# A change to a kernel

A Trainium2 kernel in raw Bass. Each change is traced through the code before it is run; then its result is given, and at the end why.

## The kernel

This version passes the check below. Parts that the changes do not touch are left out, as marked.

~~~python
from contextlib import ExitStack, contextmanager
import numpy as np
import concourse.bass as bass
from concourse import mybir
F32 = mybir.dt.float32
F16 = mybir.dt.float16
I32 = mybir.dt.int32
ALU = mybir.AluOpType
ACT = mybir.ActivationFunctionType
AX = mybir.AxisListType
RED = bass.bass_isa.ReduceOp
ds = bass.ds
P = 128
D = 256
EPS = 1e-5
CH = 16
GROUP = CH * P
AGW = D + 1
TAB_SCALE = 1024.0
HEADS, NX = 4, 4
HX = HEADS * NX
XSCALE = 1024.0
LO = 512
NJ = LO // P
BC = 8
ROWW = HEADS + HEADS * (1 + NX)
VAL = HEADS * (1 + NX)
LEVEL = 8.0
DEN_SCALE = 4096.0
FULL = 16384.0
BIG = 1e30
HID = 512
class Chain:
    def __init__(self, eng, sem):
        self.eng, self.sem, self.base, self.n = eng, sem, 0, 0
    def link(self, *instructions):
        self.mark(*instructions)
        self.catch()
    def mark(self, *instructions):
        instructions[-1].then_inc(self.sem, 1)
        self.n += 1
    def catch(self):
        self.eng.wait_ge(self.sem, self.base + self.n)
    @contextmanager
    def loop(self, count, steps):
        base, n = self.base, self.n
        with self.eng.Fori(0, count) as i:
            self.base, self.n = i * steps + (base + n), 0
            yield i
            assert self.n == steps, (self.n, steps)
        self.base, self.n = base, n + count * steps
def gnn_moe(nc, x, src, dst, W, b, W_gat, att_src, att_dst, b_gat, ln_g, ln_b, W1, b1, W2, b2, edges, out):
    N = x.shape[0]
    NT = -(-N // P)
    LAST = N - (NT - 1) * P
    NE = src.shape[0]
    NG = -(-NE // GROUP)
    TAIL = NE - (NG - 1) * GROUP
    NA = edges.shape[1]
    NB = NA // (BC * P)
    NHI = -(-N // LO)
    NTP = NHI * NJ
    HIV = NHI * VAL
    NE_X = W1.shape[0]
    PADN = NT * P - 1
    LOB_LEVEL = 16 * (NB // 2 + 1)
    ROWS_LEVEL = 16 * BC * NB // 2
    BT = 7
    assert NT % BT == 0 and NG % 2 == 0 and NB % 2 == 0 and NA % (BC * P) == 0
    NI = NG // 2
    WSTEP = 2 * NE_X * HID // NI
    WIDE = 2 * NE_X * HID - (NI - 1) * WSTEP
    LAG = 1
    BATCHES = ((0, 4), (4, 3))
    table = nc.dram_tensor("ln_table", (NT * P, 2 * D), F16, kind="Internal").ap()
    lo_rows = nc.dram_tensor("lo_rows", (NB + 2, BC * P), F16, kind="Internal").ap()
    atable = nc.dram_tensor("att_table", (NTP * P, ROWW), F32, kind="Internal").ap()
    with ExitStack() as ctx:
        def sb(name, shape, dt, where=ctx):
            return where.enter_context(nc.sbuf_tensor(name, shape, dt))
        def sem(name):
            return ctx.enter_context(nc.semaphore(name))
        X = sb("X", [P, (NT + 1) * D], F32)
        AG = sb("AG", [P, (NT + 1) * AGW], F32)
        identf = sb("identf", [P, P], F32)
        identh = sb("identh", [P, P], F16)
        H = sb("H", [P, NTP, HX], F32)
# ... lines 88 to 103 left out
        s1 = sb("s1", [P, NTP], F32)
# ... lines 105 to 108 left out
        iota_lo = sb("iota_lo", [P, LO], F16)
# ... lines 110 to 112 left out
        WT = sb("WT", [P, 2, D], F32)
        Wg = sb("Wg", [P, 2, HX], F32)
        b_bc = sb("b_bc", [P, D], F32)
# ... lines 116 to 118 left out
        stats = sb("stats", [P, BT, 6], F32)
        mv = sb("mv", [P, BT, 2], F32)
        std = sb("std", [P, BT], F32)
        rstd = sb("rstd", [P, BT], F32)
        shift = sb("shift", [P, BT], F32)
        scratch = nc.sbuf_base
        g1 = ExitStack()
        ring = sb("ring", [P, 2 * CH, 2 * D + 2], F16, g1)
        OH = sb("OH", [P, CH, 2 * P], F16, g1)
        drel_all = sb("drel_all", [P, NG * CH], F32, g1)
        sidx_all = sb("sidx_all", [P, NG * CH], I32, g1)
        drelw = sb("drelw", [P, CH], F32, g1)
        sstage = sb("sstage", [P, 2 * CH], I32, g1)
        info = sb("info", [1, 4 * NG], I32, g1)
# ... lines 133 to 144 left out
        xnb = sb("xnb", [P, D], F32, g1)
        xT = sb("xT", [P, 2, P], F32, g1)
        dgs = sb("dgs", [P, 4], F32, g1)
        ready = sb("ready", [1, 8, NG // 2 + 2], F32, g1)
        steps_of = sb("steps_of", [1, 2, NG // 2 + 2], I32, g1)
        W_see = sb("W_see", [P, 2, WIDE], F32, g1)
        b1_see = sb("b1_see", [NE_X * HID // P, P], F32, g1)
        wtmp = sb("wtmp", [P, 2], F32, g1)
        g1.close()
        g3 = ExitStack()
        S = sb("S", [P, 2, BC, LO], F16, g3)
        lob = sb("lob", [P, 2, BC * P], F16, g3)
        ST = sb("ST", [P, 2, NJ, BC * P], F16, g3)
        Hm = sb("Hm", [P, BC, HIV], F16, g3)
        M = sb("M", [P, 2, BC, 2 * HIV], F16, g3)
# ... lines 160 to 174 left out
        AS = sb("AS", [P, NTP, HEADS], F32, g3)
        AD = sb("AD", [P, NTP, HEADS], F32, g3)
        ADs = sb("ADs", [P, NTP, HEADS], F32, g3)
        NTB = sb("NTB", [P, NTP, ROWW], F32, g3)
# ... lines 179 to 189 left out
        SF = S[:, :, :, :].rearrange("p a r n -> p (a r n)").bitcast(F32)
        L = SF[:, 0:NTP * VAL].rearrange("p (t f) -> p t f", f=VAL)
# ... lines 192 to 210 left out
        PS = ctx.enter_context(nc.psum_tensor("PS", [P, 8, 512], F32))
# ... lines 212 to 232 left out
        xT_ready = sem("xT_ready")
        xh_kept = sem("xh_kept")
# ... lines 235 to 251 left out
        scales_ready = sem("scales_ready")
        y_ready = sem("y_ready")
        yT_turned = sem("yT_turned")
        yT_ready = sem("yT_ready")
        node_stats = sem("node_stats")
        node_std = sem("node_std")
        xn_turned = sem("xn_turned")
# ... lines 259 to 285 left out
        mm_done = sem("mm_done")
        xn_ready = sem("xn_ready")
        h_done = sem("h_done")
# ... lines 289 to 295 left out
        info_zeroed = sem("info_zeroed")
        win_steps = sem("win_steps")
        drel_ready = sem("drel_ready")
        mean_steps = sem("mean_steps")
        norm_steps = sem("norm_steps")
        see_steps = sem("see_steps")
        att_steps = sem("att_steps")
        level_steps = sem("level_steps")
        dve_go = sem("dve_go")
        gate_steps = sem("gate_steps")
# ... lines 306 to 316 left out
        LEVEL_SEMS = [away_ready, rows_used, turned_kept, lo_hot_ready, spread_ready, estaged, att_go, turned, lev_ready, e_ready, w_ready, self_e, self_w, mg_ready, mg_exp, level_done, ad_done, acc_done, sums_ready, level_steps]
# ... lines 318 to 322 left out
        AGh = AG[:, :].bitcast(F16).rearrange("p (t n) -> p t n", n=2 * AGW)
        PSF = PS[:, :, :].rearrange("p a b -> p (a b)")
        YT, PROD, XNT, HOUT = 2 * 512, 3 * 512, 4 * 512, 5 * 512
        def node_steps(eng, i, chain, count, step):
            s0 = eng.value_load(steps_of[0:1, 0, ds(i, 1)], min_val=0, max_val=NT + NI)
            s1 = eng.value_load(steps_of[0:1, 0, ds(i + 1, 1)], min_val=1, max_val=NT + NI + 1)
            t0 = eng.value_load(steps_of[0:1, 1, ds(i, 1)], min_val=0, max_val=NT)
            with eng.Fori(s0, s1) as u:
                if chain is not None:
                    chain.base, chain.n = u * count, 0
                step(u, nc.s_assert_within(t0 + (u - s0), 0, NT, skip_runtime_bounds_check_because="an iteration's steps end with its last complete tile"))
                if chain is not None:
                    assert chain.n == count, (chain.n, count)
        def x_of(tile):
            return X[:, ds(tile * D, D)]
        table_t = table.rearrange("(t p) w -> p t w", p=P)
# ... lines 339 to 345 left out
        def w_chunk(c):
            if c < 4:
                k, e = c // 2, c % 2 * 2
                return W1h[:, 0, k, e:e + 2, :], W1h[:, 1, k, e:e + 2, :], wstage1[:, k, e:e + 2, :], 0
            return W2h[:, 0, c - 4, :, :], W2h[:, 1, c - 4, :, :], wstage2[:, c - 4, :, :], 1
        def bcast(dram_row, n):
            return dram_row.to_broadcast([P, n])
        def flat(a):
            return a.rearrange("(a n) -> a n", a=1)
        @block.sync
        def _(sp):
# ... lines 357 to 367 left out
            sp.dma_start(Wg[:, :, :], W_gat.rearrange("(k p) c -> p k c", p=P)).then_inc(small_loaded, 16)
            sp.dma_start(b_bc[:, :], bcast(flat(b), D)).then_inc(small_loaded, 16)
            for a, row in enumerate((att_src.rearrange("h e -> (h e)"), att_dst.rearrange("h e -> (h e)"), b_gat, ln_g, ln_b)):
                sp.dma_start(small[:, a, :], bcast(flat(row), HX)).then_inc(small_loaded, 16)
            sp.sem_inc(tslot_free, 1)
            with sp.Fori(0, NT // BT) as i:
# ... lines 374 to 421 left out
        def _(pool):
# ... lines 423 to 441 left out
            pool.wait_ge(ext_ready, 1)
            nc.gpsimd.partition_all_reduce(extr[:, :], ext[:, :], P, RED.max).then_inc(ext_reduced, 1)
            nc.gpsimd.iota(iota_hi[:, :], [[1, NHI], [0, VAL]], base=0, channel_multiplier=0,
                           allow_small_or_imprecise_dtypes=True).then_inc(iota_hi_ready, 1)
# ... lines 446 to 464 left out
        def _(act):
            act.wait_ge(pads_set, 2)
            with act.Fori(0, NT // BT) as i:
                for h, (k0, nk) in enumerate(BATCHES):
                    act.wait_ge(stats_ready, i * 2 + (h + 1))
                    nc.scalar.activation(std[:, k0:k0 + nk], mv[:, k0:k0 + nk, 1], ACT.Sqrt, bias=consts[:, 0:1]).then_inc(std_ready, 1)
                    act.wait_ge(rstd_ready, i * 2 + (h + 1))
                    if h == 0:
# ... lines 473 to 479 left out
            def stage(i, h):
                before = act.value_load(info[0:1, ds(i * 2 + (NG + 2 + h), 1)], min_val=0, max_val=32 * NG)
                act.wait_ge(win_done, before + 1)
                act.wait_ge(idx_ready, 1)
                nc.scalar.copy(sstage[:, h * CH:(h + 1) * CH], sidx_all[:, ds((i * 2 + h) * CH, CH)]).then_inc(staged, 1)
            def means(u, tile):
                act.wait_ge(scales_ready, u + 1)
                act.wait_ge(idx_ready, 1)
                nc.scalar.activation(y[:, :], AG[:, ds(tile * AGW, D)], ACT.Copy, scale=dgs[:, 2:3]).then_inc(y_ready, 1)
                act.wait_ge(yT_turned, u + 1)
                nc.scalar.copy(yT[:, :, :].rearrange("p a n -> p (a n)"), PSF[:, YT:YT + D]).then_inc(yT_ready, 1)
            def normalise(u, tile):
                act.wait_ge(node_stats, u + 1)
                nc.scalar.activation(std[:, 0:1], mv[:, 0, 1:2], ACT.Sqrt, bias=consts[:, 1:2], scale=XSCALE ** -2).then_inc(node_std, 1)
                act.wait_ge(xn_turned, u + 1)
                nc.scalar.copy(xT[:, :, :].rearrange("p a n -> p (a n)"), PSF[:, XNT:XNT + D]).then_inc(xT_ready, 1)
                nc.scalar.copy(AGh[:, ds(tile, 1), 0:D].rearrange("p a n -> p (a n)"), PSF[:, XNT:XNT + D]).then_inc(xh_kept, 1)
            stage(0, 0)
            stage(0, 1)
            with act.Fori(0, NI - 1) as i:
                stage(i + 1, 0)
                node_steps(act, i, None, 0, means)
                stage(i + 1, 1)
                node_steps(act, i, None, 0, normalise)
            for i in range(NI - 1, NI + 1):
                node_steps(act, i, None, 0, means)
                node_steps(act, i, None, 0, normalise)
            act.wait_ge(nlev_ready, 1)
            levels = act.value_load(nlev[0:1, 0:1], min_val=1, max_val=1 << 17)
            with act.Fori(0, levels) as lv:
                def stage_rows(q, h):
                    nc.scalar.copy(istage[:, h * BC:(h + 1) * BC],
                                   asrc_idx[:, ds(q, 1), :].rearrange("p a r -> p (a r)")).then_inc(estaged, 1)
                def one_hot_columns(h):
                    for j in range(NJ):
                        last = nc.scalar.activation(ST[:, h, j, :], lob[:, h, :], ACT.Abs, bias=minus_node[:, j:j + 1])
                    last.then_inc(away_ready, 1)
                def cut(h):
                    flat_st = ST[:, h, :, :].rearrange("p j e -> p (j e)")
                    nc.scalar.activation(flat_st, flat_st, ACT.Relu, bias=1.0, scale=-1.0).then_inc(turned_kept, 1)
# ... lines 520 to 557 left out
            def hidden(base, w):
                for e in range(NE_X):
                    act.wait_ge(o_mm, base * 4 + (e + 1))
                    for c in range(HID // P + 1):
                        if c < HID // P:
                            act.wait_ge(h_mm, base * 16 + (e * 4 + c + 1))
                            act.wait_ge(hid_ready, base * 16 + (e * 4 + c + 1))
                            nc.scalar.activation(hh32[:, c, 0:w], PS[:, c, 0:w], ACT.Gelu,
                                                 bias=b1T[:, e * 4 + c:e * 4 + c + 1], scale=esc[:, 2:3]).then_inc(hid32_ready, 1)
                        if c > 0:
                            act.wait_ge(hid32_ready, base * 16 + (e * 4 + c))
                            nc.scalar.activation(hh[:, e % 2, 0, c - 1, 0:w], hh32[:, c - 1, 0:w], ACT.Copy, scale=esc[:, 3:4]).then_inc(hi_hid, 1)
# ... lines 570 to 573 left out
        def _(pe):
# ... lines 575 to 593 left out
                    last = nc.tensor.transpose(PS[:, 0, (kin * 2 + a) * P:(kin * 2 + a + 1) * P], W_sb[:, a, kin * P:(kin + 1) * P], identf[:, :])
            last.then_inc(wt_turned, 1)
            pe.wait_ge(prep_done, 1)
            def means(u, tile):
                pe.wait_ge(y_ready, u + 1)
                for a in range(2):
                    last = nc.tensor.transpose(PSF[:, YT + a * P:YT + (a + 1) * P], y[:, a * P:(a + 1) * P], identf[:, :])
                last.then_inc(yT_turned, 1)
                pe.wait_ge(yT_ready, u + 1)
                for a in range(2):
                    last = nc.tensor.matmul(PSF[:, PROD:PROD + D], yT[:, a, :], WT[:, a, :], start=(a == 0), stop=(a == 1))
                last.then_inc(mm_done, 1)
            def normalise(u, tile):
                pe.wait_ge(xn_ready, u + 1)
                for a in range(2):
                    last = nc.tensor.transpose(PSF[:, XNT + a * P:XNT + (a + 1) * P], xnb[:, a * P:(a + 1) * P], identf[:, :])
                last.then_inc(xn_turned, 1)
                pe.wait_ge(xT_ready, u + 1)
                for a in range(2):
                    last = nc.tensor.matmul(PSF[:, HOUT:HOUT + HX], xT[:, a, :], Wg[:, a, :], start=(a == 0), stop=(a == 1))
                last.then_inc(h_done, 1)
            pe.sem_inc(win_done, 1)
            with pe.Fori(0, NG // 2) as i:
                for h in range(2):
                    w0 = pe.value_load(info[0:1, ds(i * 2 + (NG + 3 + h), 1)], min_val=0, max_val=32 * NG)
                    w1 = pe.value_load(info[0:1, ds(i * 2 + (NG + 4 + h), 1)], min_val=1, max_val=32 * NG)
                    pe.wait_ge(rows_in[h], i * (16 * CH) + 16 * CH)
                    pe.sem_inc(pe_go, 1)
                    with pe.Fori(w0, w1) as v:
# ... lines 623 to 627 left out
                                nc.tensor.matmul(PS[:, t, 0:AGW], oh, ring[:, h * CH + k, D:2 * D + 1], start=(k == 0), stop=False, skip_group_check=True)
                                last = nc.tensor.matmul(PS[:, t, 0:D], oh, ring[:, h * CH + k, 0:D], start=False, stop=(k == CH - 1), skip_group_check=True)
                        last.then_inc(win_done, 1)
                    node_steps(pe, i, None, 0, (means, normalise)[h])
            node_steps(pe, NI, None, 0, means)
            node_steps(pe, NI, None, 0, normalise)
            pe.wait_ge(nlev_ready, 1)
            levels = pe.value_load(nlev[0:1, 0:1], min_val=1, max_val=1 << 17)
            with pe.Fori(0, levels) as lv:
                def look_up(h):
                    for r in range(BC):
                        for j in range(NJ):
                            for part in range(2):
                                last = nc.tensor.matmul(PS[:, 4 + h, r * NHI * HEADS:(r + 1) * NHI * HEADS], ST[:, h, j, r * P:(r + 1) * P],
                                                        Tad[:, part, j, :, :].rearrange("p a b -> p (a b)"),
                                                        start=(j == 0 and part == 0), stop=(j == NJ - 1 and part == 1))
                    last.then_inc(ad_done, 1)
                def add_up(h):
                    for r in range(BC):
                        for j in range(NJ):
                            for part in range(2):
                                last = nc.tensor.matmul(PS[:, j, 0:HIV], S[:, h, r, j * P:(j + 1) * P], M[:, h, r, part * HIV:(part + 1) * HIV],
                                                        start=False, stop=False, skip_group_check=True)
                    last.then_inc(acc_done, 1)
                def clear_sums(start):
                    for j in range(NJ):
                        last = nc.tensor.matmul(PS[:, j, 0:HIV], zero_l[:, :], iota_hi[:, 0:HIV], start=start, stop=not start, skip_group_check=True)
                    return last
# ... lines 656 to 677 left out
            def hid_products(e, base, tile0, nt):
                for c in range(HID // P):
                    if e > 0:
                        pe.wait_ge(hid32_ready, base * 16 + ((e - 1) * 4 + c + 1))
                    for a in range(2):
                        for wpart, xpart in ((0, 0), (0, 1), (1, 0)):
                            rhs = AGh[:, ds(tile0, nt), xpart * D + a * P:xpart * D + (a + 1) * P]
                            last = nc.tensor.matmul(PS[:, c, 0:nt * P], W1h[:, wpart, a, e, c * P:(c + 1) * P], rhs,
                                                    start=(a == 0 and wpart + xpart == 0), stop=(a == 1 and wpart == 1))
                    last.then_inc(h_mm, 1)
            def out_products(e, base, nt):
                pe.wait_ge(o_used, base * 4 + (e + 1))
                pe.wait_ge(hid_ready, base * 16 + (e * 4 + 8))
                for t in range(nt):
                    o = PS[:, 4 + 2 * (e % 2) + t // 2, (t % 2) * D:(t % 2 + 1) * D]
                    for c in range(HID // P):
                        for hpart, wpart in ((0, 0), (0, 1), (1, 0)):
                            last = nc.tensor.matmul(o, hh[:, e % 2, hpart, c, t * P:(t + 1) * P], W2h[:, wpart, e, c, :],
                                                    start=(c == 0 and hpart + wpart == 0), stop=(c == HID // P - 1 and hpart == 1))
                last.then_inc(o_mm, 1)
            def experts(base, tile0, nt):
                hid_products(0, base, tile0, nt)
                for e in range(1, NE_X):
                    hid_products(e, base, tile0, nt)
                    out_products(e - 1, base, nt)
                out_products(NE_X - 1, base, nt)
# ... lines 704 to 707 left out
        def _(v):
# ... lines 709 to 718 left out
            with steps.loop(NT // BT, 12) as i:
                for h, (k0, nk) in enumerate(BATCHES):
                    ks = slice(k0, k0 + nk)
                    def tile(k):
                        return X3[:, ds(i * BT + k, 1), :].rearrange("p a d -> p (a d)")
                    link(*[vec.bn_stats(stats[:, k, :], tile(k)) for k in range(k0, k0 + nk)])
# ... lines 725 to 733 left out
                    v.wait_ge(hi_ready, i * 2 + (h + 1))
                    vec.tensor_tensor(tstage[:, ks, 0:D], xs[:, ks, :], tstage[:, ks, D:2 * D], ALU.subtract).then_inc(lo_ready, 1)
            v.wait_ge(edges_loaded, 64)
            link(vec.tensor_scalar(dstf, dstn[0:NG, :], PADN, None, ALU.min),
# ... lines 738 to 747 left out
            v.sem_inc(nat_ready, 1)
            for r in range(8):
                v.wait_ge(nat_turned, r + 1)
                to = (sidx_all, drel_all)[r // 4][:, :].rearrange("p (g k) -> p k g", k=CH)[:, 4 * (r % 4):4 * (r % 4) + 4, :]
                vec.tensor_copy(to, PS[:, r, 0:4 * NG].rearrange("p (k g) -> p k g", k=4)).then_inc(nat_evacuated, 1)
            vec.memset(info[0:1, :], 0).then_inc(info_zeroed, 1)
            v.wait_ge(info_turned, 1)
            v.wait_ge(info_zeroed, 1)
            link(vec.tensor_copy(info[0:1, 0:NG], PS[0:1, 0, 0:NG]), vec.tensor_copy(info[0:1, NG + 3:2 * NG + 4], PS[0:1, 1, 0:NG + 1]))
            R = [ready[0:1, a, :] for a in range(8)]
            pairs = info[0:1, 0:NG].rearrange("o (i two) -> o i two", two=2)
            link(vec.memset(ready[:, :, :], float(NT)), vec.memset(steps_of[:, :, :], 0))
            link(vec.tensor_tensor(R[0][:, 0:NI], pairs[:, :, 0], pairs[:, :, 1], ALU.min))
            a, far = 0, 1
            while far < NI:
                link(vec.tensor_tensor(R[1 - a][:, 0:NI + 1 - far], R[a][:, 0:NI + 1 - far], R[a][:, far:NI + 1], ALU.min),
                     vec.tensor_copy(R[1 - a][:, NI + 1 - far:NI + 1], R[a][:, NI + 1 - far:NI + 1]))
                a, far = 1 - a, far * 2
            link(vec.tensor_scalar(R[3][:, 0:NI], iota_lo[0:1, 0:NI], float(LAG), 0.0, ALU.subtract, ALU.max))
            link(vec.tensor_tensor(R[4][:, 1:NI + 1], R[a][:, 0:NI], R[3][:, 0:NI], ALU.min), vec.memset(R[4][:, 0:1], 0.0))
            link(vec.tensor_tensor(R[5][:, 0:NI + 1], R[4][:, 1:NI + 2], R[4][:, 0:NI + 1], ALU.subtract))
            link(vec.tensor_scalar(R[6][:, 0:NI + 1], R[5][:, 0:NI + 1], 1.0, None, ALU.min),
                 vec.tensor_scalar(R[7][:, 0:NI + 1], R[4][:, 0:NI + 1], float(NT), None, ALU.subtract))
            link(vec.tensor_tensor(R[7][:, 0:NI + 1], R[7][:, 0:NI + 1], R[6][:, 0:NI + 1], ALU.mult),
                 vec.memset(R[0][:, 0:1], 0.0), vec.tensor_scalar(R[0][:, 1:NI + 2], R[5][:, 0:NI + 1], 1.0, None, ALU.max))
            link(vec.tensor_scalar(steps_of[:, 1, 0:NI + 1], R[7][:, 0:NI + 1], float(NT), None, ALU.add))
            a, far = 0, 1
            while far < NI + 2:
                link(vec.tensor_tensor(R[1 - a][:, far:NI + 2], R[a][:, far:NI + 2], R[a][:, 0:NI + 2 - far], ALU.add),
                     vec.tensor_copy(R[1 - a][:, 0:far], R[a][:, 0:far]))
                a, far = 1 - a, far * 2
            link(vec.tensor_copy(steps_of[:, 0, :], R[a]))
            v.wait_ge(nat_evacuated, 8)
            v.sem_inc(idx_ready, 1)
            v.sem_inc(info_ready, 1)
# ... lines 783 to 801 left out
            vec.memset(AG[:, :], 0.0).then_inc(agg_done, 1)
            v.wait_ge(agg_done, 1)
            v.sem_inc(prep_done, 1)
            msteps, nsteps = Chain(v, mean_steps), Chain(v, norm_steps)
            def means(u, tile):
                deg = AG[:, ds(tile * AGW + D, 1)]
                msteps.link(vec.tensor_scalar(dgs[:, 0:1], deg, 1.0, None, ALU.add))
                msteps.link(vec.reciprocal(dgs[:, 1:2], dgs[:, 0:1]))
                msteps.link(vec.tensor_scalar(dgs[:, 2:3], dgs[:, 1:2], 1.0 / TAB_SCALE, None, ALU.mult),
                            vec.tensor_tensor(dgs[:, 3:4], dgs[:, 1:2], deg, ALU.mult))
                v.sem_inc(scales_ready, 1)
                v.wait_ge(mm_done, u + 1)
                msteps.link(vec.tensor_tensor(x_of(tile), x_of(tile), PSF[:, PROD:PROD + D], ALU.add))
                msteps.link(vec.scalar_tensor_tensor(x_of(tile), b_bc[:, :], dgs[:, 3:4], x_of(tile), ALU.mult, ALU.add))
            def normalise(u, tile):
                v.sem_inc(dve_go, 1)
                nsteps.link(vec.bn_stats(stats[:, 0, :], x_of(tile)))
                v.sem_inc(dve_go, 1)
                nsteps.link(vec.bn_aggr(mv[:, 0, :], stats[:, 0, :]))
                v.sem_inc(node_stats, 1)
                v.wait_ge(node_std, u + 1)
                nsteps.link(vec.reciprocal(rstd[:, 0:1], std[:, 0:1]))
                nsteps.link(vec.tensor_scalar(xnb[:, :], x_of(tile), mv[:, 0, 0:1], rstd[:, 0:1], ALU.subtract, ALU.mult))
                v.sem_inc(xn_ready, 1)
                v.wait_ge(h_done, u + 1)
                nsteps.link(vec.tensor_scalar(H[:, ds(tile, 1), :].rearrange("p a n -> p (a n)"), PSF[:, HOUT:HOUT + HX], 1.0 / XSCALE, None, ALU.mult))
                v.wait_ge(xh_kept, u + 1)
                at = AGh[:, ds(tile, 1), :].rearrange("p a n -> p (a n)")
                nsteps.link(vec.tensor_tensor(at[:, D:2 * D], xT[:, :, :].rearrange("p a n -> p (a n)"), at[:, 0:D], ALU.subtract))
            v.wait_ge(small_loaded, 16 * 8)
            steps = Chain(v, see_steps)
            link = steps.link
            link(vec.memset(wmax[:, :], 0.0))
            v.sem_inc(see_free, 1)
            with steps.loop(NI, 2) as i:
                for h in range(2):
                    w0 = v.value_load(info[0:1, ds(i * 2 + (NG + 3 + h), 1)], min_val=0, max_val=32 * NG)
                    w1 = v.value_load(info[0:1, ds(i * 2 + (NG + 4 + h), 1)], min_val=1, max_val=32 * NG)
                    t0 = v.value_load(info[0:1, ds(i * 2 + h, 1)], min_val=0, max_val=NT - 1)
                    vec.tensor_copy(drelw[:, :], drel_all[:, ds((i * 2 + h) * CH, CH)]).then_inc(drel_ready, 1)
                    v.wait_ge(drel_ready, i * 2 + (h + 1))
                    v.sem_inc(dve_go, 1)
                    with v.Fori(w0, w1) as w:
# ... lines 845 to 847 left out
                        v.wait_ge(oh_ready, w + 1)
                        vec.tensor_scalar(drelw[:, :], drelw[:, :], 2.0 * P, None, ALU.subtract).then_inc(win_steps, 1)
                        v.wait_ge(win_steps, w + 1)
                        v.wait_ge(win_done, w + 2)
                        tile = nc.s_assert_within(t0 + (w - w0) * 2, 0, NT - 1,
                                                  skip_runtime_bounds_check_because="the windows of a group end with its last tile")
                        at = AG[:, ds(tile * AGW, 2 * AGW)].rearrange("p (t n) -> p t n", t=2)
                        vec.tensor_tensor(at, at, PS[:, 0:2, 0:AGW], ALU.add).then_inc(agg_done, 1)
                        v.wait_ge(agg_done, w + 2)
                    if h == 0:
                        node_steps(v, i, msteps, 5, means)
                    else:
                        node_steps(v, i, nsteps, 6, normalise)
                v.wait_ge(see_loaded, i * 32 + 32)
                link(vec.tensor_reduce(wtmp[:, :], W_see[:, :, :], AX.X, ALU.max, apply_absolute_value=True))
                link(vec.tensor_tensor(wmax[:, 0:2], wmax[:, 0:2], wtmp[:, :], ALU.max))
                v.sem_inc(see_free, 1)
            node_steps(v, NI, msteps, 5, means)
            node_steps(v, NI, nsteps, 6, normalise)
            v.wait_ge(b1_in, 16)
            link(vec.tensor_reduce(wmax[0:NE_X * HID // P, 2:3], b1_see[:, :], AX.X, ALU.max, apply_absolute_value=True))
            steps = Chain(v, att_steps)
# ... lines 870 to 900 left out
            NTH = [P, NTP, HEADS]
# ... lines 902 to 913 left out
                def copy_stage(q, h):
                    link(vec.tensor_copy(estage[:, h, :], lohi[:, ds(q, 1), :, :].rearrange("p a b r -> p (a b r)")))
                def hot(h, r):
                    return vec.tensor_scalar(S[:, h, r, :], iota_lo[:, :], estage[:, h, r:r + 1], None, ALU.is_equal)
# ... lines 918 to 1050 left out
            def low_parts(e, base, w):
                for c in range(HID // P):
                    v.wait_ge(hi_hid, base * 16 + (e * 4 + c + 1))
                    vec.scalar_tensor_tensor(hh[:, e % 2, 1, c, 0:w], hh32[:, c, 0:w], esc[:, 3:4], hh[:, e % 2, 0, c, 0:w],
                                             ALU.mult, ALU.subtract).then_inc(hid_ready, 1)
            def gated(e, base, tile0, nt):
                ats = [X3[:, ds(tile0 + t, 1), :].rearrange("p a d -> p (a d)") for t in range(nt)]
                for t in range(nt):
                    last = vec.scalar_tensor_tensor(ats[t], b2_bc[:, e * D:(e + 1) * D], gate[:, ds((tile0 + t) * NX + e, 1)], ats[t], ALU.mult, ALU.add)
                last.then_inc(bias_added, 1)
                v.wait_ge(bias_added, base * 4 + (e + 1))
                v.wait_ge(o_mm, base * 4 + (e + 3))
                for t in range(nt):
                    last = vec.scalar_tensor_tensor(ats[t], PS[:, 4 + 2 * (e % 2) + t // 2, (t % 2) * D:(t % 2 + 1) * D],
                                                    gates[:, ds((tile0 + t) * NX + e, 1)], ats[t], ALU.mult, ALU.add)
                last.then_inc(o_used, 1)
                v.wait_ge(o_used, base * 4 + (e + 3))
            def add_experts(base, tile0, nt):
                low_parts(0, base, nt * P)
                for e in range(1, NE_X):
                    low_parts(e, base, nt * P)
                    gated(e - 1, base, tile0, nt)
                gated(NE_X - 1, base, tile0, nt)
# ... lines 1074 to 1076 left out
_INS = ['x', 'src', 'dst', 'L0_gnn_W', 'L0_gnn_b', 'L0_ffn_W_gat', 'L0_ffn_att_src', 'L0_ffn_att_dst', 'L0_ffn_b_gat',
        'L0_ffn_ln_gamma', 'L0_ffn_ln_beta', 'L0_ffn_W1', 'L0_ffn_b1', 'L0_ffn_W2', 'L0_ffn_b2', 'L0_ffn_edge_index']
_OUTS = [((6250, 256), 'float32')]
def kernel(**inputs):
# ... lines 1081 to 1086 left out
    for name in _INS:
        a = _np.ascontiguousarray(inputs[name])
        arrays[f"in_{name}_dram"] = a
        args.append(nc.dram_tensor(f"in_{name}_dram", a.shape, _mybir.dt.from_np(a.dtype), kind="ExternalInput").ap())
    for i, (shape, dtype) in enumerate(_OUTS):
        dt = _mybir.dt.from_np(_np.dtype(dtype))
        args.append(nc.dram_tensor(f"out_{i}_dram", shape, dt, kind="ExternalOutput").ap())
# ... lines 1094 to 1098 left out
~~~

## The check

Each version is built for the chip and then run in the instruction-level simulator with its race detector on. The run must end, and the outputs must be finite and agree with the reference within bounds. A version can fail by a data race, a semaphore race, a deadlock, NaN or inf, wrong values, a read of memory that it has not written, or a refusal by the build. The simulator fills memory that was never written with NaN and refuses most reads of bytes that still belong to an earlier tile.

## Change 1, to the kernel above

~~~diff
--- before.py
+++ after.py
@@ -126,7 +126,7 @@
         ring = sb("ring", [P, 2 * CH, 2 * D + 2], F16, g1)
         OH = sb("OH", [P, CH, 2 * P], F16, g1)
         drel_all = sb("drel_all", [P, NG * CH], F32, g1)
-        sidx_all = sb("sidx_all", [P, NG * CH], I32, g1)
+        sidx_all = sb("sidx_all", [P, (NG + 2) * CH], I32, g1)
         drelw = sb("drelw", [P, CH], F32, g1)
         sstage = sb("sstage", [P, 2 * CH], I32, g1)
         info = sb("info", [1, 4 * NG], I32, g1)
@@ -146,7 +146,7 @@
         xT = sb("xT", [P, 2, P], F32, g1)
         dgs = sb("dgs", [P, 4], F32, g1)
         ready = sb("ready", [1, 8, NG // 2 + 2], F32, g1)
-        steps_of = sb("steps_of", [1, 2, NG // 2 + 2], I32, g1)
+        turn = sb("turn", [1, NG // 2 + 3], I32, g1)
         W_see = sb("W_see", [P, 2, WIDE], F32, g1)
         b1_see = sb("b1_see", [NE_X * HID // P, P], F32, g1)
         wtmp = sb("wtmp", [P, 2], F32, g1)
@@ -296,9 +296,9 @@
         info_zeroed = sem("info_zeroed")
         win_steps = sem("win_steps")
         drel_ready = sem("drel_ready")
-        mean_steps = sem("mean_steps")
-        norm_steps = sem("norm_steps")
         see_steps = sem("see_steps")
+        left_steps = sem("left_steps")
+        b1_steps = sem("b1_steps")
         att_steps = sem("att_steps")
         level_steps = sem("level_steps")
         dve_go = sem("dve_go")
@@ -323,16 +323,13 @@
         AGh = AG[:, :].bitcast(F16).rearrange("p (t n) -> p t n", n=2 * AGW)
         PSF = PS[:, :, :].rearrange("p a b -> p (a b)")
         YT, PROD, XNT, HOUT = 2 * 512, 3 * 512, 4 * 512, 5 * 512
-        def node_steps(eng, i, chain, count, step):
-            s0 = eng.value_load(steps_of[0:1, 0, ds(i, 1)], min_val=0, max_val=NT + NI)
-            s1 = eng.value_load(steps_of[0:1, 0, ds(i + 1, 1)], min_val=1, max_val=NT + NI + 1)
-            t0 = eng.value_load(steps_of[0:1, 1, ds(i, 1)], min_val=0, max_val=NT)
-            with eng.Fori(s0, s1) as u:
-                if chain is not None:
-                    chain.base, chain.n = u * count, 0
-                step(u, nc.s_assert_within(t0 + (u - s0), 0, NT, skip_runtime_bounds_check_because="an iteration's steps end with its last complete tile"))
-                if chain is not None:
-                    assert chain.n == count, (chain.n, count)
+        def left_over(eng):
+            return (eng.value_load(turn[0:1, NI + 1:NI + 2], min_val=0, max_val=NT - 1),
+                    eng.value_load(turn[0:1, NI + 2:NI + 3], min_val=1, max_val=NT))
+        def tile_of(eng, j):
+            return eng.value_load(turn[0:1, ds(j, 1)], min_val=0, max_val=NT)
+        def nth_left(done, u):
+            return nc.s_assert_within(done + u, 0, NT - 1, skip_runtime_bounds_check_because="done and left are NT together")
         def x_of(tile):
             return X[:, ds(tile * D, D)]
         table_t = table.rearrange("(t p) w -> p t w", p=P)
@@ -482,28 +479,45 @@
                 act.wait_ge(win_done, before + 1)
                 act.wait_ge(idx_ready, 1)
                 nc.scalar.copy(sstage[:, h * CH:(h + 1) * CH], sidx_all[:, ds((i * 2 + h) * CH, CH)]).then_inc(staged, 1)
-            def means(u, tile):
-                act.wait_ge(scales_ready, u + 1)
+            def mean(j, tile):
+                act.wait_ge(scales_ready, j + 1)
                 act.wait_ge(idx_ready, 1)
                 nc.scalar.activation(y[:, :], AG[:, ds(tile * AGW, D)], ACT.Copy, scale=dgs[:, 2:3]).then_inc(y_ready, 1)
-                act.wait_ge(yT_turned, u + 1)
+            def keep_yT(j):
+                act.wait_ge(yT_turned, j + 1)
                 nc.scalar.copy(yT[:, :, :].rearrange("p a n -> p (a n)"), PSF[:, YT:YT + D]).then_inc(yT_ready, 1)
-            def normalise(u, tile):
-                act.wait_ge(node_stats, u + 1)
+            def deviation(j):
+                act.wait_ge(node_stats, j + 1)
                 nc.scalar.activation(std[:, 0:1], mv[:, 0, 1:2], ACT.Sqrt, bias=consts[:, 1:2], scale=XSCALE ** -2).then_inc(node_std, 1)
-                act.wait_ge(xn_turned, u + 1)
+            def keep_xT(j):
+                act.wait_ge(xn_turned, j + 1)
                 nc.scalar.copy(xT[:, :, :].rearrange("p a n -> p (a n)"), PSF[:, XNT:XNT + D]).then_inc(xT_ready, 1)
+            def keep_high(tile):
                 nc.scalar.copy(AGh[:, ds(tile, 1), 0:D].rearrange("p a n -> p (a n)"), PSF[:, XNT:XNT + D]).then_inc(xh_kept, 1)
             stage(0, 0)
             stage(0, 1)
-            with act.Fori(0, NI - 1) as i:
+            mean(0, NT)
+            keep_yT(0)
+            deviation(0)
+            with act.Fori(0, NI) as i:
+                before, now = tile_of(act, i), tile_of(act, i + 1)
                 stage(i + 1, 0)
-                node_steps(act, i, None, 0, means)
+                mean(i + 1, now)
+                keep_xT(i)
+                keep_yT(i + 1)
+                keep_high(before)
                 stage(i + 1, 1)
-                node_steps(act, i, None, 0, normalise)
-            for i in range(NI - 1, NI + 1):
-                node_steps(act, i, None, 0, means)
-                node_steps(act, i, None, 0, normalise)
+                deviation(i + 1)
+            keep_xT(NI)
+            keep_high(tile_of(act, NI))
+            done, left = left_over(act)
+            with act.Fori(0, left) as u:
+                j, tile = u + (NI + 1), nth_left(done, u)
+                mean(j, tile)
+                keep_yT(j)
+                deviation(j)
+                keep_xT(j)
+                keep_high(tile)
             act.wait_ge(nlev_ready, 1)
             levels = act.value_load(nlev[0:1, 0:1], min_val=1, max_val=1 << 17)
             with act.Fori(0, levels) as lv:
@@ -594,25 +608,29 @@
                     last = nc.tensor.transpose(PS[:, 0, (kin * 2 + a) * P:(kin * 2 + a + 1) * P], W_sb[:, a, kin * P:(kin + 1) * P], identf[:, :])
             last.then_inc(wt_turned, 1)
             pe.wait_ge(prep_done, 1)
-            def means(u, tile):
-                pe.wait_ge(y_ready, u + 1)
+            def turn_y(j):
+                pe.wait_ge(y_ready, j + 1)
                 for a in range(2):
                     last = nc.tensor.transpose(PSF[:, YT + a * P:YT + (a + 1) * P], y[:, a * P:(a + 1) * P], identf[:, :])
                 last.then_inc(yT_turned, 1)
-                pe.wait_ge(yT_ready, u + 1)
+            def through_W(j):
+                pe.wait_ge(yT_ready, j + 1)
                 for a in range(2):
                     last = nc.tensor.matmul(PSF[:, PROD:PROD + D], yT[:, a, :], WT[:, a, :], start=(a == 0), stop=(a == 1))
                 last.then_inc(mm_done, 1)
-            def normalise(u, tile):
-                pe.wait_ge(xn_ready, u + 1)
+            def turn_xn(j):
+                pe.wait_ge(xn_ready, j + 1)
                 for a in range(2):
                     last = nc.tensor.transpose(PSF[:, XNT + a * P:XNT + (a + 1) * P], xnb[:, a * P:(a + 1) * P], identf[:, :])
                 last.then_inc(xn_turned, 1)
-                pe.wait_ge(xT_ready, u + 1)
+            def h_product(j):
+                pe.wait_ge(xT_ready, j + 1)
                 for a in range(2):
                     last = nc.tensor.matmul(PSF[:, HOUT:HOUT + HX], xT[:, a, :], Wg[:, a, :], start=(a == 0), stop=(a == 1))
                 last.then_inc(h_done, 1)
             pe.sem_inc(win_done, 1)
+            turn_y(0)
+            through_W(0)
             with pe.Fori(0, NG // 2) as i:
                 for h in range(2):
                     w0 = pe.value_load(info[0:1, ds(i * 2 + (NG + 3 + h), 1)], min_val=0, max_val=32 * NG)
@@ -628,9 +646,20 @@
                                 nc.tensor.matmul(PS[:, t, 0:AGW], oh, ring[:, h * CH + k, D:2 * D + 1], start=(k == 0), stop=False, skip_group_check=True)
                                 last = nc.tensor.matmul(PS[:, t, 0:D], oh, ring[:, h * CH + k, 0:D], start=False, stop=(k == CH - 1), skip_group_check=True)
                         last.then_inc(win_done, 1)
-                    node_steps(pe, i, None, 0, (means, normalise)[h])
-            node_steps(pe, NI, None, 0, means)
-            node_steps(pe, NI, None, 0, normalise)
+                    if h == 0:
+                        turn_xn(i)
+                        turn_y(i + 1)
+                        h_product(i)
+                        through_W(i + 1)
+            turn_xn(NI)
+            h_product(NI)
+            done, left = left_over(pe)
+            with pe.Fori(0, left) as u:
+                j = u + (NI + 1)
+                turn_y(j)
+                through_W(j)
+                turn_xn(j)
+                h_product(j)
             pe.wait_ge(nlev_ready, 1)
             levels = pe.value_load(nlev[0:1, 0:1], min_val=1, max_val=1 << 17)
             with pe.Fori(0, levels) as lv:
@@ -748,7 +777,7 @@
             v.sem_inc(nat_ready, 1)
             for r in range(8):
                 v.wait_ge(nat_turned, r + 1)
-                to = (sidx_all, drel_all)[r // 4][:, :].rearrange("p (g k) -> p k g", k=CH)[:, 4 * (r % 4):4 * (r % 4) + 4, :]
+                to = (sidx_all, drel_all)[r // 4][:, 0:NG * CH].rearrange("p (g k) -> p k g", k=CH)[:, 4 * (r % 4):4 * (r % 4) + 4, :]
                 vec.tensor_copy(to, PS[:, r, 0:4 * NG].rearrange("p (k g) -> p k g", k=4)).then_inc(nat_evacuated, 1)
             vec.memset(info[0:1, :], 0).then_inc(info_zeroed, 1)
             v.wait_ge(info_turned, 1)
@@ -756,27 +785,29 @@
             link(vec.tensor_copy(info[0:1, 0:NG], PS[0:1, 0, 0:NG]), vec.tensor_copy(info[0:1, NG + 3:2 * NG + 4], PS[0:1, 1, 0:NG + 1]))
             R = [ready[0:1, a, :] for a in range(8)]
             pairs = info[0:1, 0:NG].rearrange("o (i two) -> o i two", two=2)
-            link(vec.memset(ready[:, :, :], float(NT)), vec.memset(steps_of[:, :, :], 0))
+            link(vec.memset(sidx_all[:, NG * CH:(NG + 2) * CH], 0), vec.memset(ready[:, :, :], 0.0), vec.memset(turn[:, :], NT))
             link(vec.tensor_tensor(R[0][:, 0:NI], pairs[:, :, 0], pairs[:, :, 1], ALU.min))
             a, far = 0, 1
             while far < NI:
-                link(vec.tensor_tensor(R[1 - a][:, 0:NI + 1 - far], R[a][:, 0:NI + 1 - far], R[a][:, far:NI + 1], ALU.min),
-                     vec.tensor_copy(R[1 - a][:, NI + 1 - far:NI + 1], R[a][:, NI + 1 - far:NI + 1]))
+                link(vec.tensor_tensor(R[1 - a][:, 0:NI - far], R[a][:, 0:NI - far], R[a][:, far:NI], ALU.min),
+                     vec.tensor_copy(R[1 - a][:, NI - far:NI], R[a][:, NI - far:NI]))
                 a, far = 1 - a, far * 2
-            link(vec.tensor_scalar(R[3][:, 0:NI], iota_lo[0:1, 0:NI], float(LAG), 0.0, ALU.subtract, ALU.max))
-            link(vec.tensor_tensor(R[4][:, 1:NI + 1], R[a][:, 0:NI], R[3][:, 0:NI], ALU.min), vec.memset(R[4][:, 0:1], 0.0))
-            link(vec.tensor_tensor(R[5][:, 0:NI + 1], R[4][:, 1:NI + 2], R[4][:, 0:NI + 1], ALU.subtract))
-            link(vec.tensor_scalar(R[6][:, 0:NI + 1], R[5][:, 0:NI + 1], 1.0, None, ALU.min),
-                 vec.tensor_scalar(R[7][:, 0:NI + 1], R[4][:, 0:NI + 1], float(NT), None, ALU.subtract))
-            link(vec.tensor_tensor(R[7][:, 0:NI + 1], R[7][:, 0:NI + 1], R[6][:, 0:NI + 1], ALU.mult),
-                 vec.memset(R[0][:, 0:1], 0.0), vec.tensor_scalar(R[0][:, 1:NI + 2], R[5][:, 0:NI + 1], 1.0, None, ALU.max))
-            link(vec.tensor_scalar(steps_of[:, 1, 0:NI + 1], R[7][:, 0:NI + 1], float(NT), None, ALU.add))
-            a, far = 0, 1
-            while far < NI + 2:
-                link(vec.tensor_tensor(R[1 - a][:, far:NI + 2], R[a][:, far:NI + 2], R[a][:, 0:NI + 2 - far], ALU.add),
+            link(vec.tensor_scalar(R[3][:, 0:NI], iota_lo[0:1, 0:NI], float(LAG), 0.0, ALU.subtract, ALU.max),
+                 vec.tensor_scalar(R[2][:, 0:NI + 1], iota_lo[0:1, 0:NI + 1], 1.0, None, ALU.add))
+            link(vec.tensor_tensor(R[4][:, 0:NI], R[a][:, 0:NI], R[3][:, 0:NI], ALU.min))
+            link(vec.tensor_tensor(R[a][:, 0:NI], R[4][:, 0:NI], R[2][:, 0:NI], ALU.subtract))
+            far = 1
+            while far < NI:
+                link(vec.tensor_tensor(R[1 - a][:, far:NI], R[a][:, far:NI], R[a][:, 0:NI - far], ALU.min),
                      vec.tensor_copy(R[1 - a][:, 0:far], R[a][:, 0:far]))
                 a, far = 1 - a, far * 2
-            link(vec.tensor_copy(steps_of[:, 0, :], R[a]))
+            link(vec.tensor_tensor(R[5][:, 1:NI + 1], R[a][:, 0:NI], R[2][:, 0:NI], ALU.add))
+            link(vec.tensor_tensor(R[6][:, 0:NI], R[5][:, 1:NI + 1], R[5][:, 0:NI], ALU.subtract),
+                 vec.tensor_scalar(R[7][:, 0:NI], R[5][:, 0:NI], float(NT), None, ALU.subtract))
+            link(vec.tensor_tensor(R[7][:, 0:NI], R[7][:, 0:NI], R[6][:, 0:NI], ALU.mult))
+            link(vec.tensor_scalar(turn[:, 1:NI + 1], R[7][:, 0:NI], float(NT), None, ALU.add),
+                 vec.tensor_copy(turn[:, NI + 1:NI + 2], R[5][:, NI:NI + 1]),
+                 vec.tensor_scalar(turn[:, NI + 2:NI + 3], R[5][:, NI:NI + 1], -1.0, float(NT), ALU.mult, ALU.add))
             v.wait_ge(nat_evacuated, 8)
             v.sem_inc(idx_ready, 1)
             v.sem_inc(info_ready, 1)
@@ -802,38 +833,42 @@
             vec.memset(AG[:, :], 0.0).then_inc(agg_done, 1)
             v.wait_ge(agg_done, 1)
             v.sem_inc(prep_done, 1)
-            msteps, nsteps = Chain(v, mean_steps), Chain(v, norm_steps)
-            def means(u, tile):
+            def scales(tile):
                 deg = AG[:, ds(tile * AGW + D, 1)]
-                msteps.link(vec.tensor_scalar(dgs[:, 0:1], deg, 1.0, None, ALU.add))
-                msteps.link(vec.reciprocal(dgs[:, 1:2], dgs[:, 0:1]))
-                msteps.link(vec.tensor_scalar(dgs[:, 2:3], dgs[:, 1:2], 1.0 / TAB_SCALE, None, ALU.mult),
-                            vec.tensor_tensor(dgs[:, 3:4], dgs[:, 1:2], deg, ALU.mult))
+                steps.link(vec.tensor_scalar(dgs[:, 0:1], deg, 1.0, None, ALU.add))
+                steps.link(vec.reciprocal(dgs[:, 1:2], dgs[:, 0:1]))
+                steps.link(vec.tensor_scalar(dgs[:, 2:3], dgs[:, 1:2], 1.0 / TAB_SCALE, None, ALU.mult),
+                           vec.tensor_tensor(dgs[:, 3:4], dgs[:, 1:2], deg, ALU.mult))
                 v.sem_inc(scales_ready, 1)
-                v.wait_ge(mm_done, u + 1)
-                msteps.link(vec.tensor_tensor(x_of(tile), x_of(tile), PSF[:, PROD:PROD + D], ALU.add))
-                msteps.link(vec.scalar_tensor_tensor(x_of(tile), b_bc[:, :], dgs[:, 3:4], x_of(tile), ALU.mult, ALU.add))
-            def normalise(u, tile):
+            def add_means(j, tile):
+                v.wait_ge(mm_done, j + 1)
+                steps.link(vec.tensor_tensor(x_of(tile), x_of(tile), PSF[:, PROD:PROD + D], ALU.add))
+                steps.link(vec.scalar_tensor_tensor(x_of(tile), b_bc[:, :], dgs[:, 3:4], x_of(tile), ALU.mult, ALU.add))
                 v.sem_inc(dve_go, 1)
-                nsteps.link(vec.bn_stats(stats[:, 0, :], x_of(tile)))
+                steps.link(vec.bn_stats(stats[:, 0, :], x_of(tile)))
                 v.sem_inc(dve_go, 1)
-                nsteps.link(vec.bn_aggr(mv[:, 0, :], stats[:, 0, :]))
+                steps.link(vec.bn_aggr(mv[:, 0, :], stats[:, 0, :]))
                 v.sem_inc(node_stats, 1)
-                v.wait_ge(node_std, u + 1)
-                nsteps.link(vec.reciprocal(rstd[:, 0:1], std[:, 0:1]))
-                nsteps.link(vec.tensor_scalar(xnb[:, :], x_of(tile), mv[:, 0, 0:1], rstd[:, 0:1], ALU.subtract, ALU.mult))
+            def normalise(j, tile):
+                v.wait_ge(node_std, j + 1)
+                steps.link(vec.reciprocal(rstd[:, 0:1], std[:, 0:1]))
+                steps.link(vec.tensor_scalar(xnb[:, :], x_of(tile), mv[:, 0, 0:1], rstd[:, 0:1], ALU.subtract, ALU.mult))
                 v.sem_inc(xn_ready, 1)
-                v.wait_ge(h_done, u + 1)
-                nsteps.link(vec.tensor_scalar(H[:, ds(tile, 1), :].rearrange("p a n -> p (a n)"), PSF[:, HOUT:HOUT + HX], 1.0 / XSCALE, None, ALU.mult))
-                v.wait_ge(xh_kept, u + 1)
+            def keep_h(j, tile):
+                v.wait_ge(h_done, j + 1)
                 at = AGh[:, ds(tile, 1), :].rearrange("p a n -> p (a n)")
-                nsteps.link(vec.tensor_tensor(at[:, D:2 * D], xT[:, :, :].rearrange("p a n -> p (a n)"), at[:, 0:D], ALU.subtract))
+                steps.mark(vec.tensor_scalar(H[:, ds(tile, 1), :].rearrange("p a n -> p (a n)"), PSF[:, HOUT:HOUT + HX], 1.0 / XSCALE, None, ALU.mult))
+                v.wait_ge(xh_kept, j + 1)
+                steps.link(vec.tensor_tensor(at[:, D:2 * D], xT[:, :, :].rearrange("p a n -> p (a n)"), at[:, 0:D], ALU.subtract))
             v.wait_ge(small_loaded, 16 * 8)
             steps = Chain(v, see_steps)
             link = steps.link
             link(vec.memset(wmax[:, :], 0.0))
             v.sem_inc(see_free, 1)
-            with steps.loop(NI, 2) as i:
+            scales(NT)
+            add_means(0, NT)
+            with steps.loop(NI, 13) as i:
+                before, now = tile_of(v, i), tile_of(v, i + 1)
                 for h in range(2):
                     w0 = v.value_load(info[0:1, ds(i * 2 + (NG + 3 + h), 1)], min_val=0, max_val=32 * NG)
                     w1 = v.value_load(info[0:1, ds(i * 2 + (NG + 4 + h), 1)], min_val=1, max_val=32 * NG)
@@ -855,15 +890,28 @@
                         vec.tensor_tensor(at, at, PS[:, 0:2, 0:AGW], ALU.add).then_inc(agg_done, 1)
                         v.wait_ge(agg_done, w + 2)
                     if h == 0:
-                        node_steps(v, i, msteps, 5, means)
+                        normalise(i, before)
+                        scales(now)
                     else:
-                        node_steps(v, i, nsteps, 6, normalise)
+                        add_means(i + 1, now)
+                        keep_h(i, before)
                 v.wait_ge(see_loaded, i * 32 + 32)
                 link(vec.tensor_reduce(wtmp[:, :], W_see[:, :, :], AX.X, ALU.max, apply_absolute_value=True))
                 link(vec.tensor_tensor(wmax[:, 0:2], wmax[:, 0:2], wtmp[:, :], ALU.max))
                 v.sem_inc(see_free, 1)
-            node_steps(v, NI, msteps, 5, means)
-            node_steps(v, NI, nsteps, 6, normalise)
+            normalise(NI, tile_of(v, NI))
+            keep_h(NI, tile_of(v, NI))
+            done, left = left_over(v)
+            steps = Chain(v, left_steps)
+            link = steps.link
+            with steps.loop(left, 11) as u:
+                j, tile = u + (NI + 1), nth_left(done, u)
+                scales(tile)
+                add_means(j, tile)
+                normalise(j, tile)
+                keep_h(j, tile)
+            steps = Chain(v, b1_steps)
+            link = steps.link
             v.wait_ge(b1_in, 16)
             link(vec.tensor_reduce(wmax[0:NE_X * HID // P, 2:3], b1_see[:, :], AX.X, ALU.max, apply_absolute_value=True))
             steps = Chain(v, att_steps)
~~~

### Trace

1. Hunks in order.
 - `sidx_all` grows by 2*CH columns (128 bytes).
 - `steps_of` is replaced by `turn` [1, NI+3] I32.
 - `mean_steps` and `norm_steps` go; `left_steps` and `b1_steps` come.
 - `node_steps` is replaced by `left_over`, `tile_of`, `nth_left`.
 - ScalarE: steps split into `mean`, `keep_yT`, `deviation`, `keep_xT`, `keep_high`; the loop now runs NI trips, with `stage(i + 1, ...)` on the last too.
 - TensorE: `turn_y`, `through_W`, `turn_xn`, `h_product`, interleaved after h == 0; PSUM banks 2 to 5.
 - VectorE: `turn` is computed in rows R; steps split; loop count 13, leftover loop 11.

2. Shapes. N = 6250, so NT = 49, NHI = 13, NTP = 52. X and AG have tile NT as a dummy; `H` has 52 tiles, so index 49 is inside. NE is not printed; NI = NG/2.

3. Is the schedule right? The suffix minimum leaves R[a][i] = first tile touched by any group from 2i on. R4[i] = min(that, max(i-1, 0)). Subtracting i+1, taking a prefix minimum and adding i+1 gives R5[i+1] = min over k<=i of (R4[k] + i - k). R4 never decreases, so R5 grows by 0 or 1 each trip. R5[0] = 0 comes from `vec.memset(ready[:, :, :], 0.0)`. `turn[i+1]` is (R5[i]-NT)*diff+NT: the tile, or NT when there is none. For example R4 = 0,0,1,2 gives R5 = 0,0,0,1,2 and turn = 49,49,49,0,1. R5[NI] <= NT-1, so `left` >= 1, as its min_val states. Each doubling writes row 1-a and reads row a, with rows 2 to 7 separate.

4. Who writes the new bytes first? `turn[:, :]` and the `sidx_all` tail are memset in one caught link; `turn[0]` stays NT. Both precede `v.sem_inc(idx_ready, 1)` and `info_ready`. ScalarE passes `act.wait_ge(idx_ready, 1)` in `stage(0, 0)` before its first `tile_of`. TensorE reads `turn` only after many `xn_ready` waits. The evacuation uses `[:, 0:NG * CH]`, so the reshape still fits.

5. The extra `stage(NI, h)`. It reads info[2NG+2] and info[2NG+3]; `info[0:1, NG + 3:2 * NG + 4]` writes both. They are the start and end of the last group's windows, so the waits are for counts TensorE reaches (it starts `win_done` at 1). Columns end at (NG+2)*CH, inside. `staged` gets two increments more; its waiter is in left-out lines. They come last in order from one engine, so an earlier `>=` wait cannot be met by them in place of its own.

6. Chain counts. Trip: normalise 2, scales 3, add_means 4, keep_h 2 (a mark and a link), see 2: 13. Leftover: 3+4+2+2 = 11. `scales` looks up `steps` at call time, so it follows the rebinding. The mark in `keep_h` is caught by the following link, which waits for both counts.

7. Deadlock, prologue. TensorE adds 1 to `win_done`; ScalarE stages twice; VectorE's `scales(NT)` raises `scales_ready` to 1; mean(0), turn_y(0), keep_yT(0), through_W(0) bring `mm_done` to 1; add_means(0) brings `node_stats` to 1; deviation(0) brings `node_std` to 1.

8. Trip i. VectorE finishes group 2i; normalise(i) needs `node_std` i+1, already given. scales raises `scales_ready` to i+2. ScalarE passes `stage(i+1, 0)` since group 2i is done, then mean(i+1). TensorE: turn_xn(i), turn_y(i+1), then h_product(i) on keep_xT(i), through_W(i+1) on keep_yT(i+1). ScalarE's order mean, keep_xT, keep_yT agrees. Group 2i+1 follows, its rows staged a trip earlier. stage(i+1, 1) waits for it; VectorE's add_means(i+1) gives `node_stats`, keep_h(i) needs `h_done` and `xh_kept` i+1, both earlier. At i = NI-1 the same holds, and the tail uses j = NI. Leftover j starts at NI+1: means 0..NI make NI+1 counts. No cycle.

9. Single buffers under overlap.
 - `xT`: keep_xT(i+1) could overwrite what keep_h(i) reads. `xn_ready` for i+1 follows keep_h(i)'s link, and turn_xn waits on it.
 - `xnb`: normalise(i+1) follows `h_done` i+1.
 - `yT`: keep_yT(i+2) follows `scales_ready` i+3, after add_means(i+1) waited for `mm_done`.
 - `dgs`: scales for the next tile follows that same `mm_done`, so mean's read of column 2 has ended.
 - `mv`, `std`: add_means(i+1) rewrites `mv` after `node_std` i+1; deviation(i+1) rewrites `std` after VectorE's reciprocal.

10. PSUM. The Trainium skill's PSUM page makes two engines in one bank and quadrant a collision. Bank 4 is read by keep_xT and keep_high while TensorE writes banks 2, 5, 3 and later 0 and 1. The next write to bank 4, turn_xn(i+1), follows keep_h(i), which waited on `xh_kept`. Bank 3 is rewritten only after add_means and `scales_ready`; bank 5 after keep_h's link; bank 2 after keep_yT, through `yT_ready`. No pair meets.

11. Does keep_high overlap the h = 1 windows? TensorE starts them after `yT_ready` i+2, but keep_high(before) is issued after keep_yT(i+1), so VectorE's `vec.tensor_tensor(at, at, ...)` is not ordered with it. A real tile `before` lies under the first tile of all later groups, so addresses differ. The dummy is the question: a window starting at tile 48 spans 48 and 49, and keep_high(NT) writes tile 49. That needs before == NT in a trip whose odd group reaches tile 48. If dst is in order, before is NT in the first three trips, when groups lie at low tiles; later trips advance one tile each while the edges pass at least about one tile per trip, which LAG = 1 suggests. With unordered dst every group would reach tile 48 and this would race. The drawn order is not printed; windows by first tile and the suffix minimum suggest ordered edges.

12. Dummy values. With AG zero there and degree 0, X tile NT gains nothing. Its initial content is set in left-out lines. The columns written by keep_high and keep_h are floats 0 to 255, so the degree at 256 stays. If X there is zero, everything stays zero; H tile 49 gets zeros.

13. First use of banks 2 and 3 is now before group 0. `pe.wait_ge(prep_done, 1)` precedes it, and VectorE's `nat_evacuated` waits precede `prep_done`. `Wg` is covered, since `xn_ready` follows VectorE's `small_loaded` wait.

14. Weighing. Counts, waits, banks and single buffers close. The riskiest new access is `keep_high(before)` beside the odd group's window add on AG; for real tiles the suffix minimum in `turn` closes it, while the dummy tile leaves a doubt that rests on the order of dst. The forecast is a pass, with a data race as the next possibility.

Verdict before the run: it passes the check (chance of passing: 77 in 100).

### Result

The version passed the check.

## Why change 1 passed

A near version deadlocked:

~~~text
DeadlockException: Deadlock detected!
simulate(): machine quiescent with 19 timeline(s) still parked — deadlock:
  Core 0: ACT waits for PE, PE waits for ACT.
  The program has branches, so an instruction said to be still to come may never run.
  Core 0: ACT is stuck at I-586 (EventSemaphore, just before kernel.py:481): win_done (Sem139) is 0 and must be >= 1. PE I-1213 (EventSemaphore, just after kernel.py:619) would add 1, but comes 4 instructions after I-1208, where PE is stuck; 2 more instructions would add to it.
[cut]
~~~

From that version to this one:

~~~diff
--- before.py
+++ after.py
@@ -629,7 +629,7 @@
                     last = nc.tensor.matmul(PSF[:, HOUT:HOUT + HX], xT[:, a, :], Wg[:, a, :], start=(a == 0), stop=(a == 1))
                 last.then_inc(h_done, 1)
+            pe.sem_inc(win_done, 1)
             turn_y(0)
             through_W(0)
-            pe.sem_inc(win_done, 1)
             with pe.Fori(0, NG // 2) as i:
                 for h in range(2):
~~~

The change moves the first tile step ahead of the windows: ScalarE now runs `stage(0, 0)` and `stage(0, 1)`, then `mean(0, NT)`, while TensorE runs `turn_y(0)` and `through_W(0)` before its loop. ScalarE's `stage` holds `act.wait_ge(win_done, before + 1)`, so even with `before` at 0 it needs one increment of `win_done`. The line that supplies it is `pe.sem_inc(win_done, 1)`, printed ahead of `turn_y(0)`.

In the near version that increment stands after `through_W(0)`. TensorE then stops in `turn_y(0)` at `pe.wait_ge(y_ready, j + 1)`, and `y_ready` comes only from ScalarE's `mean(0, NT)`, issued after both stages. ScalarE stops in `stage(0, 0)`. The message says this: ACT waits for PE and PE for ACT, with `win_done` 0 where 1 is needed, and the increment I-1213 coming 4 instructions after I-1208, where PE is stuck. That I-1208 is the wait on `y_ready` is likely; the uncut part does not name it.

The deciding rule comes from the code: each engine runs its own stream in order, so an increment behind a blocked wait is never issued. After the prologue the orders mean, keep_xT, keep_yT on ScalarE and turn_xn, turn_y, h_product, through_W on TensorE agree.

On a chip. No chip run of this version is shown, and a pass in the simulator leaves that open.

The trace in hindsight. The forecast was right. Step 7 decided it: it puts TensorE's increment of `win_done` first, then the two stages, then mean(0) and turn_y(0), the order whose reversal deadlocks in the near version. Step 8 closes the later trips; its counts, and 13 and 11 in step 6, recount correctly. Step 11 left a doubt about `keep_high(before)` on dummy tile 49 beside a window at tile 48 and rested on a guess about the order of dst; the pass shows no such race for the inputs run, and other edge orders are not run. Step 12 rested on left-out lines for the content of X at tile NT; no NaN turned up. Step 5 left the waiter on `staged` unseen; the run reported no semaphore race there.

To carry over. When a software pipeline gains a prologue before its loop, check that each seed increment another engine needs to reach that prologue's producer is issued before the first wait of the prologue on its own engine.
